# A change to a kernel

A Trainium2 kernel in raw Bass. Each change is traced through the code before it is run; then its result is given, and at the end why.

## The inputs

From the reference program:

~~~python
kernel_name = 'mk_gnn_resnorm_d4_gnn_r32_20a787'
~~~

The reference program's inputs, by name, type and shape:

~~~text
x: float32 [6250, 64]
src: int32 [100000]
dst: int32 [100000]
edge_attr_32: float32 [100000, 32]
edge_type_2: int32 [100000]
L0_gnn_relation_emb: float32 [2, 64]
L0_gnn_att_w: float32 [128, 1]
L0_gnn_att_b: float32 [1]
L0_gnn_W_w: float32 [64, 64]
L0_gnn_W_b: float32 [64]
L1_gnn_W_std: float32 [64, 64]
L1_gnn_a_src_std: float32 [64]
L1_gnn_a_dst_std: float32 [64]
L1_gnn_b_std: float32 [64]
L1_gnn_W_skip: float32 [128, 64]
L1_gnn_a_src_skip: float32 [64]
L1_gnn_a_dst_skip: float32 [64]
L1_gnn_b_skip: float32 [64]
L2_gnn_Wq: float32 [64, 64]
L2_gnn_bq: float32 [64]
L2_gnn_Wk: float32 [64, 64]
L2_gnn_bk: float32 [64]
L2_gnn_Wf: float32 [64, 64]
L2_gnn_bf: float32 [64]
L3_gnn_Wq: float32 [3, 64, 64]
L3_gnn_Wk: float32 [3, 64, 64]
L3_gnn_Wv: float32 [3, 64, 64]
L3_gnn_Wo: float32 [3, 64, 64]
L3_gnn_We: float32 [3, 32, 4]
L3_gnn_Wem: float32 [3, 160, 32]
L3_gnn_bem: float32 [3, 32]
L3_gnn_gn: float32 [3, 64]
L3_gnn_bn: float32 [3, 64]
L3_gnn_ge: float32 [3, 32]
L3_gnn_be: float32 [3, 32]
~~~

## The kernel

This version passes the check below. Parts that the changes do not touch are left out, as marked.

~~~python
from contextlib import ExitStack, contextmanager
import math
import numpy as np
import concourse.bass as bass
from concourse import mybir
F32 = mybir.dt.float32
I32 = mybir.dt.int32
BF16 = mybir.dt.bfloat16
F32R = mybir.dt.float32r
ALU = mybir.AluOpType
ACT = mybir.ActivationFunctionType
AX = mybir.AxisListType
P = 128
N, E, D, DE, NH = 6250, 100000, 64, 32, 4
C = -(-N // P)
NP = P * C
K = 28
# ... lines 18 to 22 left out
REP = 4
# ... lines 24 to 27 left out
class Link:
    def __init__(self, eng, sem, base=0):
        self.eng, self.sem, self.base, self.n = eng, sem, base, 0
# ... lines 31 to 36 left out
class Signals(dict):
    def __init__(self, nc, ctx, prefix, names, pairs):
        self.all = []
        for n in names.split():
            self[n] = ctx.enter_context(nc.semaphore(prefix + n))
            self.all.append(self[n])
        for n in pairs.split():
            self[n] = [ctx.enter_context(nc.semaphore(f"{prefix}{n}{i}")) for i in range(2)]
            self.all += self[n]
# ... lines 46 to 68 left out
class Phase:
    def __init__(self, nc, ctx):
        self.nc, self.ctx, self.opened, self.sems = nc, ctx, ExitStack(), []
# ... lines 72 to 80 left out
    def psum(self, name, shape):
        return self.ctx.enter_context(self.nc.psum_tensor(f"{name}_{self.nc.next_id()}", shape, F32))
# ... lines 83 to 105 left out
    return bass.IndirectOffsetOnAxis(ap=ap, axis=0)
def bc(ap, n):
    return ap.unsqueeze(len(ap.shape)).to_broadcast([*ap.shape, n])
def mid(ap, n):
    return ap.unsqueeze(1).to_broadcast([ap.shape[0], n, ap.shape[1]])
# ... lines 111 to 120 left out
    return (work, later), (halves, dict(pairs=[P, 2, K, P]))
def start(nc, g, a):
    with phase(nc) as ph:
# ... lines 124 to 128 left out
        banks = ph.psum("banks", [P, 8, 512])[:]
        g.key = ph.sbuf("key", [P, KT])
        g.ones = ph.sbuf("ones", [P, P])
        g.before, g.after = ph.sbuf("before", [P, P]), ph.sbuf("after", [P, P])
        ph.now = ph.block(drained=False)
        ready = prepare(nc, g, a, ph, banks, work, halves, later["b_rows"])
        layer0_edges(nc, g, a, ph, banks, later, ready)
def prepare(nc, g, a, ph, banks, tiles, halves, b_rows):
# ... lines 137 to 164 left out
    ps_hist, ps_cum, ps_tot, ps_w = (banks[:, i] for i in range(2, 6))
# ... lines 166 to 186 left out
    def _(act):
        act.wait_ge(s["zeros_set"], 1)
        act.dma_start(g.d_b64[0:EP, :].rearrange("(p k) w -> p (k w)", p=P).rearrange("p (r x) -> p r x", x=1568),
                      mid(zeros[:], KT * D // 1568)).then_inc(s["b_zeroed"], 16)
        for r in range(REP):
            act.dma_start(g.d_acc[r][0:2 * NP, :].rearrange("(p k) w -> p (k w)", p=P)
                          .rearrange("p (r x) -> p r x", x=1568),
                          mid(zeros[:], 2 * C * D // 1568)).then_inc(s["acc_zeroed"], 16)
# ... lines 195 to 209 left out
    def _(gp):
        gp.iota(iota_i[:], [[1, P]], base=0, channel_multiplier=0).then_inc(s["pool_link"], 1)
        gp.iota(pcol_i[:], [[0, 1]], base=0, channel_multiplier=1).then_inc(s["pool_link"], 1)
        gp.iota(ncol_i[:], [[P, C]], base=0, channel_multiplier=1).then_inc(s["pool_link"], 1)
        gp.iota(row_i[:], [[1, C]], base=0, channel_multiplier=C).then_inc(s["pool_link"], 1)
        gp.iota(kpos, [[1, KT]], base=0, channel_multiplier=KT).then_inc(s["pool_link"], 1)
# ... lines 216 to 221 left out
    def _(v):
        link = Link(v, s["dve_link"])
# ... lines 224 to 238 left out
        with v.Fori(0, LOOPS) as t:
            for b in range(2):
                cols = bass.ds((2 * t + b) * K, K)
# ... lines 242 to 256 left out
        nc.vector.tensor_copy(sums[:, 0], count[:]).then_inc(s["ready"], 1)
# ... lines 258 to 283 left out
        for part, ids in enumerate((hi_f, lo_f)):
# ... lines 285 to 312 left out
        nc.vector.tensor_scalar(bnd[:, 5:6], bnd[:, 4:5], -1.0, BIG, ALU.add, ALU.mult).then_inc(s["ready"], 1)
# ... lines 314 to 318 left out
    def _(pe):
# ... lines 320 to 332 left out
        pe.wait_ge(s["ready"], 1)
# ... lines 334 to 340 left out
        pe.wait_ge(s["ready"], 2)
# ... lines 342 to 347 left out
def layer0_edges(nc, g, a, ph, banks, tiles, ready):
# ... lines 349 to 351 left out
    SG_BANKS = len(SG)
# ... lines 353 to 368 left out
    dot = ph.sbuf("dot", [P, C])
    prime = ph.sbuf("prime", [1, 2 * REP])
    ps_key, ps_sum, ps_same = (banks[:, 0], banks[:, 1]), banks[:, 2:2 + SG_BANKS], (banks[:, 6], banks[:, 7])
# ... lines 372 to 376 left out
    def _(sp):
# ... lines 378 to 380 left out
        with sp.Fori(0, LOOPS) as t:
            for b in range(2):
                cols = bass.ds((2 * t + b) * K, K)
                sp.wait_ge(s["b_turned"], 2 * t + b + 1)
                sp.dma_start(b_rows[:, 1 - b], edge_rows_after(g.d_b64, K)[:, cols, :]).then_inc(s["b_loaded"][1 - b], 16)
    @block.vector
    def _(v):
        nc.vector.memset(ps_same[0][:, 0:MASK_ROWS * K], 0.0)
        nc.vector.memset(mask_rows(ps_same[1])[:, :, 0:1], 0.0).then_inc(s["zeros_set"], 1)
# ... lines 390 to 405 left out
        with v.Fori(0, LOOPS) as t:
            for b in range(2):
                chunk = 2 * t + b
                link = Link(v, s["dve_link"], chunk * LINKS)
                cols = bass.ds(chunk * K, K)
                v.wait_ge(s["pairs_used"][b], t + 1)
                nc.vector.tensor_copy(key_f[:, b], g.key[:, cols]).then_inc(s["keys_f"], 1)
                v.wait_ge(s["keys_f"], chunk + 1)
                for i, (k0, k1) in enumerate(KG):
                    v.wait_ge(s["keys_turned"], len(KG) * chunk + i + 1)
                    pr = nc.vector.tensor_tensor(
                        pairs[:, b, k0:k1, :], ps_key[i % 2][:].rearrange("p (k e) -> p k e", e=P),
                        bc(key_f[:, b, k0:k1], P), ALU.is_equal)
# ... lines 419 to 421 left out
                link(nc.vector.scalar_tensor_tensor(first, g.seed[:, 0:D], g.same[:, bass.ds(chunk * K, 1)], first,
                                                    ALU.mult, ALU.add))
                for f0, f1 in SPREAD:
                    part = flat(b_f[:, b, f0:f1, :])
                    last = nc.vector.tensor_tensor_scan(part, ps_same[b][:, 0:MASK_ROWS * K], part, 0.0,
                                                        ALU.mult, ALU.add)
                last.then_inc(s["spread_done"][b], 1)
                v.wait_ge(s["spread_done"][b], t + 1)
# ... lines 430 to 432 left out
                for k0, k1 in KG:
                    last = nc.vector.tensor_tensor(earlier[:, k0:k1, :], pairs[:, b, k0:k1, :],
                                                   mid(g.after[:], k1 - k0), ALU.mult)
# ... lines 436 to 445 left out
    def _(pe):
        for b in range(2):
            pe.sem_inc(s["pairs_used"][b], 1)
        with pe.Fori(0, LOOPS) as t:
            for b in range(2):
# ... lines 451 to 461 left out
                pe.wait_ge(s["spread_done"][b], t + 1)
# ... lines 463 to 469 left out
    def _(act):
        act.sem_inc(s["sums_copied"], 1)
        act.sem_inc(s["b_turned"], 1)
        def turn_b(chunk, b, loads):
            nc.scalar.copy(mask_rows(ps_same[b])[:, :, 1:], mid(g.same[:, bass.ds(chunk * K + 1, K - 1)], MASK_ROWS))
# ... lines 475 to 479 left out
        act.wait_ge(ready["first_rows"], 16 * K)
# ... lines 481 to 493 left out
    def _(gp):
# ... lines 495 to 497 left out
        gp.wait_ge(ready["b_zeroed"], 16)
        gp.wait_ge(ready["firsts_ready"], 1)
        gp.wait_ge(ready["loaded"], 16 * 7)
# ... lines 501 to 503 left out
        gp.wait_ge(ready["acc_zeroed"], 16 * 2 * REP)
# ... lines 505 to 517 left out
                                          compute_op=ALU.add).then_inc(added[b][r], 16)
        for r in range(REP):
            for b in range(2):
                gp.wait_ge(added[b][r], 16 * (PER * LOOPS + 1))
        gp.wait_ge(s["x_spread"], 16 * C)
# ... lines 523 to 529 stand in the diff
KF_RING = 3
AHEAD = 2
# ... lines 532 to 539 stand in the diff
assert SETS * SET == C
def edge_tiles(kind, update=False, clear=None, **_):
    X = COLS.get(kind, 0)
    multi_kind = kind == "multi"
    H = NH if multi_kind else 1
    R = D + 2 * H
    TW = {"gat": D + 2, "dot": 2 * D, "multi": 2 * D + DE if update else 2 * D}[kind]
    BW = {"gat": 1, "dot": D, "multi": D + DE if update else D}[kind]
    EW = DE if kind == "multi" else 1
    tiles = dict(b_f=[P, 2, BW, K], values=[P, 2, R, K], state=[P, K, R], e_rows=[P, 2, K, EW],
                 e_T=[P, K // 4 if kind == "multi" else 1, P], sq=[P, K, EW],
                 zeros=[P, 96])
    tiles.update(mx=[D + H, P + 1], sm=[D + H, P + 1], fac=[D + H, 2, P])
    if kind == "multi":
        tiles.update(em_rows=[P, 1, K, EW], em_out=[P, K, EW])
# ... lines 555 to 565 stand in the diff
        self.keys = ph.sbuf("keys", [P, X, P])
        self.member = ph.sbuf("member", [P, X, SET])
        if self.wide:
            self.hot = ph.sbuf("hot", [P, 2, X // 2, SETS, P], F32R)
            self.pair = ph.sbuf("pair", [P, 2, SETS, KF, SET], F32R)
        else:
            self.hot = ph.sbuf("hot", [P, 2, X, SETS, P], F32R)
            self.pair = g.pair
def step_keys(g, X, step):
    return g.d_key[bass.ds(((step - 1) * PICKED + PICKED - X) * P, X * P)].partition_broadcast(P)
def load_first_keys(nc, g, sp, pk):
    sp.dma_start(pk.keys[:], step_keys(g, pk.X, pk.first + 1)).then_inc(pk.s["keys_loaded"], 16)
def one_hots(nc, g, act, pk, n, place, first=False):
# ... lines 579 to 581 left out
    for j in range(SETS):
        last = nc.scalar.activation(pk.hot[:, place, :, j, :], pk.keys[:], ACT.Abs,
                                    bias=g.row[:, j * SET:j * SET + 1], scale=-1.0)
    last.then_inc(pk.s["hot_link"], 1)
def one_hots_end(nc, act, pk, n, place):
    X = pk.X
    act.wait_ge(pk.s["hot_link"], n)
    for i0, i1 in ((0, X // 2), (X // 2, X)):
        part = pk.hot[:, place, i0:i1].rearrange("p x s e -> p (x s e)")
        last = nc.scalar.activation(part, part, ACT.Relu, bias=1.0, scale=-1.0)
    last.then_inc(pk.s["hot_made"], 1)
def half_hots(nc, g, act, pk, n, m, first=False):
    if not first:
        act.wait_ge(pk.s["cols_done"], pk.X * (n - 2) + 2 * (m + 1))
    act.wait_ge(pk.s["keys_loaded"], 16 * n)
    for j in range(SETS):
        last = nc.scalar.activation(pk.hot[:, m, :, j, :], pk.keys[:, 2 * m:2 * m + 2, :], ACT.Abs,
                                    bias=g.row[:, j * SET:j * SET + 1], scale=-1.0)
    last.then_inc(pk.s["hot_link"], 1)
    act.wait_ge(pk.s["hot_link"], 2 * (n - 1) + m + 1)
    part = pk.hot[:, m].rearrange("p x s e -> p (x s e)")
    nc.scalar.activation(part, part, ACT.Relu, bias=1.0, scale=-1.0).then_inc(pk.s["hot_made"], 1)
def split_set(nc, g, v, pk, j, heads, part):
    link = Link(v, pk.s["pair_link"], j)
    link(nc.vector.tensor_scalar(heads.bitcast(I32), part.bitcast(I32), HIGH, None, ALU.bitwise_and))
    nc.vector.tensor_copy(pk.pair[:, 0, j].rearrange("p w c -> p c w"), heads)
    nc.vector.tensor_tensor(pk.pair[:, 1, j].rearrange("p w c -> p c w"), part, heads,
                            ALU.subtract).then_inc(pk.s["pairs_made"], 1)
    v.wait_ge(pk.s["pairs_made"], j + 1)
# ... lines 611 to 617 stand in the diff
    table = {"gat": g.d_t66, "dot": g.d_t128, "multi": g.d_t160 if update else g.d_t128}[kind]
    TW = table.shape[1]
    v0 = TW - D if kind != "gat" else 0
    k0 = TW - 2 * D
    spread = {"gat": g.d_b1, "dot": g.d_b64, "multi": g.d_b96 if update else g.d_b64}[kind]
    BW = spread.shape[1]
    seed0 = D + 1 if kind == "gat" else 0
    states = g.d_e72 if kind == "multi" else g.d_e66
    multi = kind == "multi"
    EW = DE if multi else 1
    G4 = K // 4
    HALVES = ((0, 4), (4, G4))
    wide_rows = kind != "gat"
    MR = SPREAD_ROWS if wide_rows else 1
    PARTS = 1
    HEAD_ROWS = D // NH
    HF = D // H
    if multi:
        FR = HF // 2
        SCANS = [(h * HF + f, h * HF + f + FR, h * FR) for h in range(H) for f in range(0, HF, FR)]
    else:
# ... lines 639 to 645 stand in the diff
                   "b_loaded b_turned spread_done mask_ready q_first q_done carried em_first em_spread factors_wide states_done states_turned zeros_set "
                   "states_half tails_wide tails_turned join_link tails_shifted tails_exp tails_joined tails_given stored "
                   "first_link",
                   "idx_ready e_loaded gathered rows_used e_ready e_stored em_loaded em_stored", "edge_")
    rows = rows["rows"]
    b_f, values, state, e_rows, e_T, sq, zeros = (tiles[n] for n in "b_f values state e_rows e_T sq zeros".split())
    dot = kind == "dot"
    if dot:
        b_rows = g.h[:, 0:K, :]
        lent = views(flat(g.proj[:]), dict(prod=[P, K, D], found=[P, KF, SET]))
        prod, found = lent["prod"], lent["found"]
    else:
        b_rows, prod = tiles["b_rows"], tiles["prod"]
    idx = ph.sbuf("idx", [P, 2, K], I32)
    given = ph.sbuf("given", [P, FZ])
    carry = ph.sbuf("carry", [P, D]) if kind != "gat" else None
# ... lines 662 to 671 left out
    wide = ph.sbuf("tail_maxima", [P, FZ])
    mx, sm, fac = (tiles[n] for n in "mx sm fac".split())
    if X:
        picks, keys, hot, member = pk.s, pk.keys[:], pk.hot, pk.member
        if not dot:
            found = tiles["found"]
        HB = 2 if dot else 1
        AH, AT = pk.ahead, pk.first
# ... lines 680 to 688 stand in the diff
    weights = ps_w[:, 0:H * K].rearrange("p (h k) -> p h k", k=K)
    keep_z = ps_w[:, H * K:2 * H * K].rearrange("p (h k) -> p h k", k=K)
    keep = flat(ps_keep)[:, 0:(H * FR if multi else FR) * K].rearrange("p (f k) -> p f k", k=K)
    ps_t, ps_b = banks[:, 3, 0:2 * P], banks[:, 3, 2 * P:2 * P + 2 * FZ]
    THIRDS = [(i, q, min(q + 3, G4)) for i, q in enumerate(range(0, G4, 3))]
    def product(i, q0, q1):
        return ps_both[:, i, 0:(q1 - q0) * (16 + P)].rearrange("p (q x) -> p q x", x=16 + P)
    em_rows, em_out = (tiles[n] for n in ("em_rows", "em_out")) if multi else (None, None)
# ... lines 697 to 708 left out
    def _(sp):
        if multi:
            sp.dma_start(w_cat[:], a["w_cat"]).then_inc(s["loaded"], 16)
            if not update:
                sp.dma_start(g.d_em[EP:EP + K, :], g.d_edge[0:K, :]).then_inc(s["em_stored"][1], 16)
            if update:
                sp.dma_start(gs[:], a["e_norm"].partition_broadcast(P)).then_inc(s["loaded"], 16)
        for n in range(2, 2 if not X else 3 if dot else AH + 4):
            sp.wait_ge(picks["hot_made"], HB * (n - 1))
            sp.dma_start(keys, step_keys(g, X, n + AT)).then_inc(picks["keys_loaded"], 16)
        if clear is not None:
            sp.wait_ge(s["zeros_set"], 1)
        sp.wait_ge(ready["spread_done"], 16 * C)
        if update:
# ... lines 723 to 727 left out
        def one(t, b, more):
            chunk = 2 * t + b
            cols = bass.ds(chunk * K, K)
            if multi:
                if update:
                    sp.wait_ge(s["e_stored"][b], 16 * (t + 1))
                sp.sem_inc(s["sp_steps"], 1)
                sp.dma_start(e_rows[:, b], edge_rows(g.d_edge)[:, cols, :]).then_inc(s["e_loaded"][b], 16)
            sp.wait_ge(s["b_turned"], chunk + 2)
            sp.dma_start(b_rows[:], edge_rows_after(spread, 2 * K)[:, cols, :]).then_inc(s["b_loaded"], 16)
            if update:
                sp.sem_inc(s["sp_steps"], 1)
                sp.wait_ge(s["norm_filled"], chunk + 1)
                sp.dma_start(em_rows[:, 0], edge_rows_after(g.d_em, K)[:, cols, :]).then_inc(s["em_loaded"][0], 16)
            if X and more:
                sp.sem_inc(s["sp_steps"], 1)
                if dot:
                    sp.wait_ge(picks["hot_made"], 2 * (chunk + 2))
                    sp.dma_start(keys, step_keys(g, X, chunk + 3 + AT)).then_inc(picks["keys_loaded"], 16)
                else:
                    sp.wait_ge(picks["hot_made"], chunk + AH + 3)
                    sp.dma_start(keys, step_keys(g, X, chunk + AH + 4 + AT)).then_inc(picks["keys_loaded"], 16)
            if clear is not None:
                sp.dma_start(edge_rows(clear)[:, cols, :], mid(zeros[:], K)).then_inc(s["e_stored"][b], 16)
            if kind == "dot":
                sp.dma_start(edge_rows(g.d_edge)[:, cols, :],
                             edge_rows(a["edge_pad"])[:, cols, :]).then_inc(s["e_stored"][b], 16)
        pairs(sp, one)
        if multi and not update:
            sp.wait_ge(s["em_stored"][1], 16)
        if update:
            sp.wait_ge(s["em_loaded"][0], 16 * (CHUNKS + 1))
        if kind == "dot" or clear is not None:
# ... lines 761 to 763 left out
    def _(gp):
        def gather(t, b, columns):
# ... lines 766 to 768 left out
            for k in range(columns):
                gp.indirect_dma_start(rows[:, b, k, :], None, table[:, :],
# ... lines 771 to 777 left out
        gp.wait_ge(ready["spread_done"], 16 * C)
        gp.wait_ge(ready["seeded"], 16)
# ... lines 780 to 782 left out
    def _(act):
# ... lines 784 to 787 left out
        def widen_mask(start):
            nc.scalar.copy(same_w[:, :, 1:], mid(g.same[:, bass.ds(start + 1, K - 1)], MR)).then_inc(s["mask_ready"], 1)
# ... lines 790 to 795 left out
        def save_product(chunk, cols):
# ... lines 797 to 802 left out
            act.dma_start(edge_rows(g.d_em)[:, cols, :], em_out[:]).then_inc(s["em_stored"][0], 16)
# ... lines 804 to 807 left out
        for n in range(2, AH + 3 if X and not dot else 2):
            one_hots(nc, g, act, pk, n, n % 2, n == 2)
            one_hots_end(nc, act, pk, n, n % 2)
        for b in range(2):
            if update:
                act.dma_start(prime[0:1, 2 + b:3 + b], g.d_x[0:1, 0:1]).then_inc(s["e_stored"][b], 16)
        if multi:
            act.dma_start(prime[0:1, 4:5], g.d_x[0:1, 0:1]).then_inc(s["em_stored"][0], 16)
        act.wait_ge(s["state_init"], 1)
        widen_mask(0)
        for b in range(2):
            turn_b(b, b)
        if dot:
            half_hots(nc, g, act, pk, 2, 0)
        def one(t, b, more):
            chunk = 2 * t + b
            cols = bass.ds(chunk * K, K)
# ... lines 825 to 830 stand in the diff
                act.wait_ge(s["pre_ready"], chunk + 1)
                nc.scalar.activation(norm, norm, ACT.Gelu_apprx_tanh).then_inc(s["gelu_done"], 1)
                act.wait_ge(s["centred"], chunk + 1)
                nc.scalar.activation(sq[:], norm, ACT.Square).then_inc(s["squared"], 1)
                act.wait_ge(s["var_ready"], chunk + 1)
# ... lines 836 to 838 left out
                act.dma_start(edge_rows(g.d_edge)[:, cols, :], e_rows[:, b]).then_inc(s["e_stored"][b], 16)
            if wide_rows:
                act.wait_ge(s["q_done"], chunk + 1)
                widen_mask((chunk + 1) * K)
            if multi:
                copy_logits(chunk)
            if X and not dot and more:
# ... lines 846 to 850 left out
            nc.scalar.activation(first_f[:], factors[:, 0, :, 0], ACT.Exp).then_inc(s["exps_done"], 1)
            for h in range(H):
                wide = nc.scalar.activation(keep[:, h * FR:(h + 1) * FR, 1:], mid(factors[:, 0, h, 1:], FR), ACT.Exp)
            wide.then_inc(s["factors_wide"], 1)
            if multi:
# ... lines 856 to 863 stand in the diff
                act.wait_ge(s["spread_done"], (PARTS + 1) * (chunk + 1) + 1)
            if update:
                act.wait_ge(s["em_first"], chunk + 2)
            turn_b(chunk + 2, b)
            act.wait_ge(s["stored"], 16 * (chunk + 1))
# ... lines 869 to 873 left out
            act.dma_start(edge_rows(states)[:, cols, :], state[:]).then_inc(s["stored"], 16)
            if dot and more:
                half_hots(nc, g, act, pk, chunk + 3, 0)
# ... lines 877 to 880 left out
        for b in range(2):
            if update:
                act.wait_ge(s["e_stored"][b], 16 * (LOOPS + 1))
        if multi:
            act.wait_ge(s["em_stored"][0], 16 * (CHUNKS + 1))
    @block.tensor
    def _(pe):
# ... lines 888 to 898 stand in the diff
                                              start=(j, part) == (0, 0), stop=(j, part) == (SETS - 1, 1))
                mm.then_inc(picks["cols_done"], 1)
        def wide_columns(n, first=False):
            for i in range(X):
                pe.wait_ge(picks["hot_made"], 2 * (n - 1) + i // 2 + 1)
                if not first or i >= 2:
                    pe.wait_ge(picks["cols_taken"], X * (n - 1) + i - 1)
                for h in range(2):
                    for j in range(SETS):
                        for part in range(2):
                            mm = nc.tensor.matmul(ps_cols[i][:, h], hot[:, i // 2, i % 2, j, :],
                                                  flat(pk.pair[:, part, j, h * HALF:(h + 1) * HALF, :]),
                                                  start=(j, part) == (0, 0), stop=(j, part) == (SETS - 1, 1))
                mm.then_inc(picks["cols_done"], 1)
        if dot:
            pe.wait_ge(picks["pairs_made"], SETS)
# ... lines 915 to 919 left out
            pe.wait_ge(picks["cols_taken"], X * CHUNKS)
        elif X:
            pe.wait_ge(picks["pairs_made"], SETS)
# ... lines 923 to 928 left out
        def join_tails():
# ... lines 930 to 932 left out
            nc.tensor.transpose(ps_t[0:FZ, 0:P], g.tail[:, 0:FZ], g.ident[:])
            nc.tensor.transpose(ps_t[0:FZ, P:2 * P], wide[:], g.ident[:]).then_inc(s["tails_turned"], 1)
            pe.wait_ge(s["tails_joined"], 1)
            nc.tensor.transpose(ps_b[:, 0:FZ], sm[:, 0:P], g.ident[0:FZ, 0:FZ])
            nc.tensor.transpose(ps_b[:, FZ:2 * FZ], mx[:, 0:P], g.ident[0:FZ, 0:FZ]).then_inc(s["tails_given"], 1)
# ... lines 938 to 940 left out
        pe.wait_ge(s["loaded"], 16 * (2 if update else 1))
# ... lines 942 to 949 left out
        def sums(chunk, b, round_):
# ... lines 951 to 961 left out
            for i, (q0, q1) in enumerate(HALVES):
                mm = nc.tensor.matmul(ps_em[:, i, 0:(q1 - q0) * P], g.ident[:], rows[:, b, 4 * q0:4 * q1, 0:DE],
                                      start=False, stop=True)
            mm.then_inc(s["pre_ready"], 1)
        with pe.Fori(0, LOOPS) as t:
            for b in range(2):
                chunk = 2 * t + b
                if update:
# ... lines 970 to 983 left out
    LINKS = {"gat": 6, "dot": 12, "multi": 17 if update else 11}[kind] + (1 + X if dot else 3 if X else 0)
    @block.vector
    def _(v):
        def wide_take(n, buf, i, link):
            if i == 0:
                link(nc.vector.tensor_tensor(member[:], mid(g.iota[:, 0:SET], X),
                                             bc(g.in_set[:, n + AT - 1, PICKED - X:], SET), ALU.is_equal))
            v.wait_ge(picks["cols_done"], X * (n - 1) + i + 1)
            nc.vector.tensor_tensor(found.rearrange("p (h w) c -> p h w c", h=2),
                                    ps_cols[i].rearrange("p h (w c) -> p h w c", c=SET),
                                    member[:, i].unsqueeze(1).unsqueeze(1).to_broadcast([P, 2, HALF, SET]),
                                    ALU.mult).then_inc(picks["cols_taken"], 1)
            v.wait_ge(picks["cols_taken"], X * (n - 1) + i + 1)
# ... lines 997 to 1003 stand in the diff
                nc.vector.tensor_tensor(found[:, i - i0], ps_cols[i].rearrange("p (w c) -> p w c", c=SET),
                                        mid(member[:, i], TW), ALU.mult).then_inc(picks["cols_taken"], 1)
            v.wait_ge(picks["cols_taken"], X * (n - 1) + i1)
            link(nc.vector.tensor_reduce(rows[:, buf, at + i0:at + i1, :], found[:, 0:i1 - i0], AX.X, ALU.add))
# ... lines 1008 to 1011 left out
        if dot:
            link = Link(v, s["first_link"])
            for i in range(X):
                wide_take(1, 0, i, link)
        if not X or dot:
            v.wait_ge(ready["spread_done"], 16 * C)
            v.wait_ge(ready["seeded"], 16)
        if clear is not None:
            nc.vector.memset(zeros[:], 0.0).then_inc(s["zeros_set"], 1)
        nc.vector.memset(maxima[:], -BIG)
        nc.vector.memset(values[:, 1], 0.0)
        nc.vector.memset(keep[:, :, 0:1], 0.0)
        if multi:
            nc.vector.memset(keep_z[:, :, 0:1], 0.0)
        nc.vector.memset(same_w[:, :, 0:1], 0.0).then_inc(s["state_init"], 1)
        for b in range(2):
            v.sem_inc(s["states_turned"], 1)
        v.sem_inc(s["we_read"], 1)
        v.sem_inc(s["em_copied"], 1)
        v.wait_ge(s["state_init"], 1)
        if update:
            v.wait_ge(s["loaded"], 32)
        def spread_value(chunk, b, start, before):
            v.wait_ge(s["b_turned"], chunk + 1)
            first = b_f[:, b, :, 0]
            nc.vector.scalar_tensor_tensor(first, before, g.same[:, bass.ds(start, 1)], first,
                                           ALU.mult, ALU.add).then_inc(s["spread_done"], 1)
            v.wait_ge(s["spread_done"], 2 * chunk + 1)
            v.wait_ge(s["mask_ready"], chunk + 1)
            part = flat(b_f[:, b])
            nc.vector.tensor_tensor_scan(part, ps_same[:, 0:K], part, 0.0, ALU.mult, ALU.add).then_inc(s["spread_done"], 1)
        def first_q(chunk, b):
            v.wait_ge(s["b_turned"], chunk + 1)
            v.wait_ge(s["carried"], chunk + 1)
            first = b_f[:, b, 0:D, 0]
            nc.vector.scalar_tensor_tensor(first, carry[:], g.same[:, bass.ds(chunk * K, 1)], first,
                                           ALU.mult, ALU.add).then_inc(s["q_first"], 1)
            v.wait_ge(s["q_first"], chunk + 1)
            v.wait_ge(s["mask_ready"], chunk + 1)
        def spread_q(b, i):
            for f0 in range(0, HEAD_ROWS, MR):
                last = nc.vector.tensor_tensor_scan(ps_q[:, f0 * K:(f0 + MR) * K], ps_same[:, 0:MR * K],
# ... lines 1054 to 1061 left out
        def first_em(chunk, b, before):
            v.wait_ge(s["b_turned"], chunk + 1)
            first = b_f[:, b, D:, 0]
            nc.vector.scalar_tensor_tensor(first, before, g.same[:, bass.ds(chunk * K, 1)], first,
                                           ALU.mult, ALU.add).then_inc(s["em_first"], 1)
        def spread_em(chunk, b):
            v.wait_ge(s["em_first"], chunk + 1)
            v.wait_ge(s["mask_ready"], chunk + 1)
            for f0 in range(D, BW, MR):
                part = flat(b_f[:, b, f0:f0 + MR, :])
                last = nc.vector.tensor_tensor_scan(part, ps_same[:, 0:MR * K], part, 0.0, ALU.mult, ALU.add)
            last.then_inc(s["em_spread"], 1)
        if X and not dot:
            link = Link(v, s["first_link"])
            for n in range(1, AH + 1):
                at = KG - X * (AH + 1 - n)
                take(n, 0, at, 0, EARLY, link)
                take(n, 0, at, EARLY, X, link)
            take(AH + 1, 0, KG, 0, EARLY, link)
            v.wait_ge(ready["spread_done"], 16 * C)
            v.wait_ge(ready["seeded"], 16)
        if wide_rows:
# ... lines 1084 to 1086 left out
        if update:
            first_em(0, 0, g.seed[:, D:BW])
            spread_em(0, 0)
        if X and not dot:
            take(AH + 1, 0, KG, EARLY, X, link)
        def one(t, b, more):
            chunk = 2 * t + b
            link = Link(v, s["dve_link"], chunk * LINKS)
            G, B, V = rows[:, b], b_f[:, b].rearrange("p f k -> p k f"), values[:, b]
            cut_c = g.cut[:, bass.ds(chunk * K, K)]
            if wide_rows:
                first_q(chunk, b)
                link(spread_q(b, 0))
                if update:
                    v.wait_ge(s["em_spread"], chunk + 1)
                    first_em(chunk + 1, 1 - b, b_f[:, b, D:, K - 1])
            else:
                v.wait_ge(s["spread_done"], 2 * (chunk + 1))
            v.wait_ge(s["gathered"][b], 16 * (KG * (t + 1) - (X * AH if X and b == 0 else 0)))
            nc.vector.tensor_copy(idx[:, b], g.src[:, bass.ds((chunk + 2) * K, K)]).then_inc(s["idx_ready"][b], 1)
            if update:
# ... lines 1108 to 1114 left out
                nc.vector.scalar_tensor_tensor(norm, bc(stat[:, 0], DE), -1.0 / DE, norm,
# ... lines 1116 to 1121 left out
                link(nc.vector.tensor_tensor(norm, norm, mid(gs[:, 0], K), ALU.mult))
                v.wait_ge(s["rooted"], chunk + 1)
                link(nc.vector.reciprocal(stat[:, 1], stat[:, 1]))
                link(nc.vector.tensor_tensor(norm, norm, bc(stat[:, 1], DE), ALU.mult))
                nc.vector.tensor_tensor(e, norm, mid(gs[:, 1], K), ALU.add).then_inc(s["e_ready"][b], 1)
            if kind == "gat":
# ... lines 1128 to 1130 left out
            else:
                for i in range(0 if not update else 2, NH):
# ... lines 1133 to 1146 left out
                if kind == "dot":
                    link(nc.vector.scalar_tensor_tensor(logits[:, 0], logits[:, 0], 0.2, logits[:, 0],
                                                        ALU.mult, ALU.max))
                if dot and (more or b == 0):
# ... lines 1151 to 1161 left out
            link(nc.vector.tensor_tensor(factors[:, 0], maxima[:, :, 0:K], mid(cut_c, H), ALU.add))
# ... lines 1163 to 1207 left out
        widen_maxima(nc, wide, values[:, 1, FZ:R, K - 1], D, H).then_inc(s["tails_wide"], 1)
        link = Link(v, s["join_link"])
# ... lines 1210 to 1221 left out
PART_BUFS = 2
TURNS = ((0, 4), (4, GC))
assert C == NG * GC and GC <= 8
def node_tiles(kind, width=D, extra=False, w_o=None, out_w=0, out=None, lent=False, **_):
    R = D + 2 * (NH if kind == "multi" else 1)
    summing = kind == "sum"
    tiles = dict(agg=[P, C, D], part=[P, PART_BUFS if summing else 1, 2, REP, GC * D if summing else 1],
                 st=[P, C, 1 if summing else R], own=[P, 1 if summing else GC, D], tmp=[P, GC, D + 2])
    if lent:
        tiles.update(tmp=[P, GC, KF], out=[P, C, out_w - KF], kf=[P, KF_RING, GC, KF])
# ... lines 1232 to 1237 left out
def nodes(nc, g, ph, banks, turned, tiles, kind, rows=None, bias=None, gelu=False, renew=False, w_o=None, h_norm=None, copy=None,
# ... lines 1239 to 1241 left out
    H = NH if kind == "multi" else 1
    FZ = D + H
    R = FZ + H
    states = g.d_e72 if kind == "multi" else g.d_e66
    gat, multi, summing = kind == "gat", kind == "multi", kind == "sum"
# ... lines 1247 to 1250 left out
    PARTS, BUFS = 2 * REP, PART_BUFS
# ... lines 1252 to 1271 left out
    part, st, own, heads = (tiles[n] for n in "part st own tmp".split())
# ... lines 1273 to 1345 left out
    def _(v):
        link = Link(v, s["dve_link"])
        def join():
# ... lines 1349 to 1358 left out
            nc.vector.tensor_copy(merged[:, FZ:R], both[:, D:FZ]).then_inc(s["scanned"], 1)
# ... lines 1360 to 1365 left out
        def finish(j):
            cols = slice(*groups[j])
            v.wait_ge(s[f"collected{j}"], 16 * (PARTS if summing else GC))
# ... lines 1369 to 1404 left out
            nc.vector.tensor_tensor(fresh[:, cols, :], own[:], mid(bias_sb[:], GC), ALU.add).then_inc(s["summed"], 1)
        def normalise(j, n=0):
            cols = slice(*groups[j])
# ... lines 1408 to 1437 left out
        def split(j):
            v.wait_ge(s["result_copied"], NB * (j + 1))
            part = kf[:, j % KF_RING] if lent else g.proj[:, slice(*groups[j]), :]
# ... lines 1441 to 1459 left out
    def _(act):
# ... lines 1461 to 1463 left out
        def first_hots():
            if pk.wide:
                for m in range(2):
                    half_hots(nc, g, act, pk, 1, m, True)
# ... lines 1468 to 1472 left out
        def functions(j):
            cols = slice(*groups[j])
            if gat:
                act.wait_ge(s["shifted"], j + 1)
                nc.scalar.activation(flat(share[:]), flat(share[:]), ACT.Exp).then_inc(s["exp_done"], 1)
            if gelu:
                act.wait_ge(s["summed"], j + 1)
                nc.scalar.activation(fresh[:, cols, :], fresh[:, cols, :], ACT.Gelu).then_inc(s["gelu_done"], 1)
# ... lines 1481 to 1523 left out
    def _(pe):
# ... lines 1525 to 1528 left out
        for p, (step, j) in enumerate(order):
            src, src_T, w = turned_rows(step, j)
            ready = "summed" if step == "mix" else "normed" if norm else "gelu_done"
            pe.wait_ge(s[ready], j + 1)
# ... lines 1533 to 1559 left out
    def _(gp):
# ... lines 1561 to 1572 left out
        if out_w:
            d, f0, f1 = spread
            for j, (c0, c1) in enumerate(groups):
                gp.wait_ge(s["result_copied"], NB * (j + 1))
                for c in range(c0, c1):
                    gp.indirect_dma_start(d[:, :], offset(g.idx_first[:, c:c + 1]),
                                          out[:, c, f0 - at_out:f1 - at_out], None).then_inc(s["spread_done"], 16)
            tables_stored(gp)
            gp.indirect_dma_start(g.seed[:, 0:seed[1]], None, seed[0][:, :],
                                  offset(g.dst0[:])).then_inc(s["seeded"], 16)
    return dict(s, copied=NB * NG)
def layer(nc, g, node, edge=None):
    with phase(nc) as ph:
        turned, rows = ph.shared("turned", *[f for f, _ in (node_tiles(**node), edge_tiles(**edge) if edge else ({}, {}))])
# ... lines 1587 to 1593 stand in the diff
class Graph:
    pass
def build(nc, a, out):
    g = Graph()
    with ExitStack() as ctx:
        def sb(name, shape, dt=F32):
            return ctx.enter_context(nc.sbuf_tensor(name, shape, dt))
# ... lines 1601 to 1604 left out
        g.ident, g.iota = sb("ident", [P, P]), sb("iota", [P, P])
        g.pcol = sb("pcol", [P, 1])
        g.row = sb("row", [P, C])
        g.same, g.cut = sb("same", [P, KT + 2 * K]), sb("cut", [P, KT])
        g.src = sb("src", [P, KT + 2 * K], I32)
        g.in_set = sb("in_set", [P, STEPS, PICKED])
# ... lines 1611 to 1625 left out
        g.d_key = dram("d_key", [(STEPS + 1) * PICKED * P])
        start(nc, g, a)
        def w_edges(i):
            return {k: a[k][i] for k in ("w_cat", "e_norm")}
        with scratch(nc, "proj", [P, C, D + 2]) as proj:
          g.proj = proj
          with scratch(nc, "pair", [P, 2, SETS, D + 2, SET], F32R) as pair:
            g.pair = pair
# ... lines 1634 to 1640 stand in the diff
                              **dict(gat, weights=g.gat_w[:, 0, :])), dict(kind="gat", clear=g.d_b96, ahead=2))
          layer(nc, g, dict(kind="gat", rows=g.x, bias=a["b_skip"], renew=True, lent=True, weights=a["l2_w"], extra=True,
                            out_w=3 * D, tables=[(g.d_t128, 0, 2 * D), (g.d_q64, 2 * D, 3 * D)],
                            spread=(g.d_b64, 2 * D, 3 * D), seed=(g.d_q64, D)), dict(kind="dot", a=a, ahead=0))
        layer(nc, g, dict(kind="dot", rows=g.x, copy=g.h, weights=a["l3_w0"], extra=True, out_w=192,
                          tables=[(g.d_t128, 0, 128), (g.d_q64, 128, 192)], spread=(g.d_b64, 128, 192),
                          seed=(g.d_q64, D)), dict(kind="multi", a=w_edges(0)))
        with nc.Fori(0, 2) as i:
            layer(nc, g, dict(kind="multi", rows=g.h, w_o=a["w_o"][i], h_norm=a["h_norm"][i], weights=a["l3_w"][i + 1],
                              extra=True, out_w=256, tables=[(g.d_t160, 0, 160), (g.d_q96, 160, 256)],
                              spread=(g.d_b96, 160, 256), seed=(g.d_q96, 96)),
                  dict(kind="multi", a=w_edges(i + 1), update=True))
        layer(nc, g, dict(kind="multi", w_o=a["w_o"][2], h_norm=a["h_norm"][2], store=out))
_OUT = ((N, D), "float32")
def lay_out(x, src, dst, edge_attr_32, edge_type_2, L0_gnn_relation_emb, L0_gnn_att_w, L0_gnn_att_b, L0_gnn_W_w,
# ... lines 1656 to 1687 left out
    return {
# ... lines 1689 to 1695 left out
        "l0_w": np.concatenate([L0_gnn_W_w.T, L0_gnn_W_b[None]]),
# ... lines 1697 to 1701 left out
        "w_o": L3_gnn_Wo, "h_norm": np.stack([L3_gnn_gn, L3_gnn_bn], 1),
# ... lines 1703 to 1715 left out
~~~

## The check

Each version is built for the chip and then run in the instruction-level simulator with its race detector on. The run must end, and the outputs must be finite and agree with the reference within bounds. A version can fail by a data race, a semaphore race, a deadlock, NaN or inf, wrong values, a read of memory that it has not written, or a refusal by the build. The simulator fills memory that was never written with NaN and refuses most reads of bytes that still belong to an earlier tile. The race detector takes semaphore waits and drains, with what follows from them, as order. Queue order serves between TensorE's matmuls and transposes, except in the row-tile case below; on another engine it does not order a compute instruction's write after an earlier compute instruction's read, whatever the distance. It also counts as data races, when nothing orders them, two engines on one PSUM bank and 32-partition quadrant, reads included; two matmuls from different row tiles of one tiling mode into one bank and quadrant; and two Pool instructions in which different Q7 cores both read or both write the same 16 partitions, the cores being counted from each operand's start partition. A wait on an engine's compute instruction covers its earlier compute instructions. Most reads of SBUF or PSUM bytes last written under another tensor's name are refused, padding included.

## Change 1, to the kernel above

~~~diff
--- before.py
+++ after.py
@@ -523,7 +523,8 @@
 NG = 7
 GC = C // NG
 GROUPS = [(j * GC, (j + 1) * GC) for j in range(NG)]
-COLS = {"gat": 7, "dot": 4}
+COLS = {"gat": 8, "dot": 4}
+FIRST_COLS = 7
 PICKED = max(COLS.values())
 HALF = D
 KF = 2 * D
@@ -532,8 +533,7 @@
 STEPS = AHEAD + CHUNKS
 SETS = 7
 SET = C // SETS
-RING = 5
-EARLY = 3
+RING = 6
 HIGH = -4096
 KEYS = (STEPS + 1) * PICKED
 KEY_TURNS = [(r, min(r + P, KEYS)) for r in range(0, KEYS, P)]
@@ -555,11 +555,11 @@
     if kind != "dot":
         tiles.update(b_rows=[P, K, BW], prod=[P, K, D if multi_kind else 1])
     if kind == "gat":
-        tiles.update(found=[P, max(EARLY, X - EARLY), TW, SET])
+        tiles.update(found=[P, X // 2, TW, SET])
     return dict(rows=[P, 2, K, TW]), tiles
 class Picks:
-    def __init__(self, nc, g, ph, kind, ahead):
-        X = self.X = COLS[kind]
+    def __init__(self, nc, g, ph, kind, ahead, cols=None):
+        X = self.X = cols or COLS[kind]
         self.ahead, self.first = ahead, AHEAD - ahead
         self.wide = kind == "dot"
         self.s = ph.signals("hot_link hot_made keys_loaded cols_done cols_taken pair_link pairs_made", prefix="pick_")
@@ -611,7 +611,7 @@
 def widen_maxima(nc, out, maxima, width, heads):
     nc.vector.tensor_copy(out[:, 0:width].rearrange("p (h d) -> p h d", h=heads), bc(maxima, width // heads))
     return nc.vector.tensor_copy(out[:, width:width + heads], maxima)
-def edges(nc, g, ph, banks, rows, tiles, ready, kind, pk=None, a=None, update=False, clear=None, ahead=0):
+def edges(nc, g, ph, banks, rows, tiles, ready, kind, pk=None, a=None, update=False, clear=None, ahead=0, cols=None):
     H = NH if kind == "multi" else 1
     FZ = D + H
     R = FZ + H
@@ -639,7 +639,8 @@
         FR = FZ // 2 + 1
         SCANS = [(0, FR, 0), (FR, FZ, 0)]
     FA = SCANS[len(SCANS) // 2 - 1][1]
-    X = COLS.get(kind, 0)
+    X = pk.X if pk else 0
+    EARLY = X // 2
     KG = K - X
     s = ph.signals("pool_steps sp_steps we_read state_init dve_link logits_done exps_done loaded e_turned e_copied "
                    "we_product we_ready em_copied norm_filled pre_ready gelu_done centred squared var_ready rooted tail_saved "
@@ -680,9 +681,12 @@
         if dot:
             ps_cols = [banks[:, 2 * (i % 2):2 * (i % 2) + 2, 0:SET * HALF] for i in range(X)]
         else:
-            ps_cols = [banks[:, i % RING, 0:SET * TW] for i in range(X)]
+            bank_of = [i if i < RING else i - RING // 2 - 1 for i in range(X)]
+            ps_cols = [banks[:, i, 0:SET * TW] for i in bank_of]
     ps_eT, ps_em, ps_both, ps_same, ps_w, ps_keep = (
         banks[:, 0], banks[:, 1:3], banks[:, 1:4], banks[:, 5, 256:], banks[:, 5], banks[:, 6:8])
+    if kind == "gat":
+        ps_w, ps_same = banks[:, 7, 512 - 2 * K:512 - K], banks[:, 7, 512 - K:]
     ps_q = banks[:, 4, 0:HEAD_ROWS * K]
     q_rows = ps_q.rearrange("p (f k) -> p f k", k=K)
     same_w = ps_same[:, 0:MR * K].rearrange("p (f k) -> p f k", k=K)
@@ -825,6 +829,8 @@
             if not wide_rows:
                 act.wait_ge(s["spread_done"], (PARTS + 1) * (chunk + 1))
                 widen_mask((chunk + 1) * K)
+            if dot and (more or b == 0):
+                half_hots(nc, g, act, pk, chunk + 2, 1)
             if multi and not update:
                 turn_e(chunk)
             if update:
@@ -856,8 +862,6 @@
                 save_product(chunk, cols)
             if X and not dot and more:
                 one_hots_end(nc, act, pk, chunk + AH + 3, (b + AH + 1) % 2)
-            if dot and (more or b == 0):
-                half_hots(nc, g, act, pk, chunk + 2, 1)
             if wide_rows:
                 act.wait_ge(s["q_done"], chunk + 1)
             else:
@@ -888,11 +892,11 @@
         def columns(n, place, first=False):
             pe.wait_ge(picks["hot_made"], n)
             for i in range(X):
-                if i >= RING:
-                    pe.wait_ge(picks["cols_taken"], X * (n - 1) + i - RING + 1)
+                users = [x for x in range(X) if bank_of[x] == bank_of[i]]
+                if i > users[0]:
+                    pe.wait_ge(picks["cols_taken"], X * (n - 1) + users[0] + 1)
                 elif not first:
-                    last_user = max(x for x in range(X) if x % RING == i)
-                    pe.wait_ge(picks["cols_taken"], X * (n - 2) + last_user + 1)
+                    pe.wait_ge(picks["cols_taken"], X * (n - 2) + users[-1] + 1)
                 for j in range(SETS):
                     for part in range(2):
                         mm = nc.tensor.matmul(ps_cols[i], hot[:, place, i, j, :], flat(g.pair[:, part, j]),
@@ -997,7 +1001,7 @@
             link(nc.vector.tensor_reduce(rows[:, buf, KG + i, :], found, AX.X, ALU.add))
         def take(n, buf, at, i0, i1, link):
             if i0 == 0:
-                link(nc.vector.tensor_tensor(member[:], mid(g.iota[:, 0:SET], X), bc(g.in_set[:, n + AT - 1, :], SET),
+                link(nc.vector.tensor_tensor(member[:], mid(g.iota[:, 0:SET], X), bc(g.in_set[:, n + AT - 1, PICKED - X:], SET),
                                              ALU.is_equal))
             for i in range(i0, i1):
                 v.wait_ge(picks["cols_done"], X * (n - 1) + i + 1)
@@ -1587,7 +1591,7 @@
         wide, chunk = ph.shared("wide", *[f for _, f in (node_tiles(**node), edge_tiles(**edge) if edge else ({}, {}))])
         banks = ph.psum("banks", [P, 8, 512])[:]
         ph.now = ph.block()
-        pk = Picks(nc, g, ph, edge["kind"], edge["ahead"]) if edge and edge["kind"] in COLS else None
+        pk = Picks(nc, g, ph, edge["kind"], edge["ahead"], edge.get("cols")) if edge and edge["kind"] in COLS else None
         ready = nodes(nc, g, ph, banks, turned, wide, pk=pk, **node)
         if edge:
             edges(nc, g, ph, banks, rows, chunk, ready, pk=pk, **edge)
@@ -1634,7 +1638,7 @@
             gat = dict(out=proj, out_w=D + 2, from_sbuf=True, tables=[(g.d_t66, 0, D + 2)],
                        spread=(g.d_b1, D + 1, D + 2), seed=(g.d_t66, D + 2))
             std = dict(gat, weights=g.gat_w[0:D, 1, :])
-            layer(nc, g, dict(kind="sum", rows=g.x, w_o=a["l0_w"], **std), dict(kind="gat", ahead=0))
+            layer(nc, g, dict(kind="sum", rows=g.x, w_o=a["l0_w"], **std), dict(kind="gat", ahead=0, cols=FIRST_COLS))
             with nc.Fori(0, 3):
                 layer(nc, g, dict(kind="gat", rows=g.h, bias=a["b_std"], gelu=True, **std), dict(kind="gat", ahead=2))
             layer(nc, g, dict(kind="gat", rows=g.xh, bias=a["b_std"], gelu=True, width=2 * D,
~~~

### Trace

1. Hunks, in the diff's order.
 - `COLS["gat"]` 7→8, so `PICKED` 7→8; `FIRST_COLS = 7`. Touches `d_key`, `in_set`, `keys`, `hot`, `member`.
 - `RING` 5→6 and the global `EARLY` is dropped.
 - `found` becomes `X // 2`.
 - `Picks` and `edges` take `cols`; `X` comes from `pk.X`; `EARLY = X // 2` is local.
 - `bank_of` maps columns to PSUM banks.
 - For gat, `ps_w` and `ps_same` move from bank 5 to bank 7.
 - The dot `half_hots(chunk + 2, 1)` moves up in ACT's step.
 - `columns` waits by bank users.
 - `take` slices `in_set` by `PICKED - X`.
 - Calls pass `cols`.

2. Do `cols` and shapes agree? For X=7, `step_keys` starts at `PICKED - X` = 1 and `in_set[:, ..., 1:]` matches it. `found` is sized from `edge_tiles`, where `COLS` gives 8, so 4 columns; X=7 needs max(3, 4) = 4 and X=8 needs 4. `edge_tiles` swallows `cols` through `**_`. Shapes agree.

3. Row places. AHEAD=2, X=8 gives KG=20; `at = KG - X * (AH + 1 - n)` gives 4, 12, 20 for n=1, 2, 3, none negative. The gather wait, `16 * (KG * (t + 1) - (X * AH ...))`, is 16·4 on the first trip, matching 4 gathered columns if the left-out `gather` call follows X. Links: member plus two reduces is 3, as in `3 if X`.

4. Column banks. X=8: columns 0 to 5 in banks 0 to 5, 6→6-3-1=2, 7→3. Width is `SET * TW` = 7·66 = 462 ≤ 512. At n=1, column 6 waits `cols_taken` 3 and column 7 waits 4; DVE's early part takes 0 to 3, giving 4. At n=2, column 0 waits 1, column 2 waits 7 (column 6 taken), column 3 waits 8, column 5 waits 6. At n=30 the same with 8·28 added. X=7: column 6 waits 3, and EARLY=3 gives 3. Neither order nor progress is broken.

5. Could bank 5 still be in use by the node part when `columns(1)` first writes it? PE waits `pairs_made` at `SETS`, and `split(j)` starts with `v.wait_ge(s["result_copied"], NB * (j + 1))`, so the split follows the copies out of PSUM for every group. That chain closes it for results.

6. The moved `half_hots`, dot, n=chunk+2, m=1. It waits `cols_done` 4·chunk+4, that is every column of step chunk+1, taken by DVE in step chunk-1. Keys: `keys_loaded` 16·(chunk+2); SP issues that load in its step chunk-1 after `hot_made` 2·(chunk+1), raised in ACT's step chunk-1. For chunk=0, SP's prologue load n=2 serves. `hot_link` at chunk 0: two from the first hots, one from n=2 m=0, and this is the fourth; it waits 2·1+1+1=4. At chunk 1 it is the sixth and waits 6. At the last chunk 27 (`b == 1`, not more) it is skipped, as before. No cycle.

7. Now the PSUM move. For gat H=1, FZ=65, `FR = FZ // 2 + 1` = 33. `keep` is `flat(ps_keep)[:, 0:924]` over `banks[:, 6:8]`: bank 6 whole and bank 7 columns 0 to 411. New `ps_w` is bank 7 columns 456 to 483, new `ps_same` 484 to 511. No byte overlaps. Before the change `ps_w` and `ps_same` were in bank 5 and shared no bank with `keep`; now all three share bank 7 on all four quadrants.

8. Disjoint columns do not help: the Trainium skill's PSUM page says that two different engines on one bank × quadrant at once collide, whether or not they touch the same bytes, ScalarE reads against VectorE reads included. So every ACT access of `keep` must be ordered against every DVE access of `weights` and `ps_same`, and every `widen_mask` against DVE's reads of `keep`.

9. Startup: DVE memsets `keep` and `same_w`, then `state_init`; ACT waits `state_init` before `widen_mask(0)`; DVE's scan waits `mask_ready`. Ordered.

10. ACT `widen_mask` in a step against DVE's `keep` scans of the step before: ACT stores `state` between, which needs finished states; the exact wait lies in left-out lines 869-873. A fault here is not shown.

11. ACT's wide exponent, `nc.scalar.activation(keep[:, h * FR:(h + 1) * FR, 1:], ..., ACT.Exp)`, writes 33·27 elements across banks 6 and 7 and only then raises `factors_wide`. The instruction before it, writing `first_f`, already raises `exps_done`. What may DVE do between the two? A separate `exps_done` lets DVE go on with the values while ACT still widens the factors. The value product needs `weights`, which is `ps_w`, now in bank 7. A DVE read of `weights` after `exps_done` and before `factors_wide` is unordered with ACT's `keep` write.

12. The second candidate is `spread_value(chunk + 1, ...)`. Its scan reads `ps_same[:, 0:K]`, waiting only `b_turned`, `spread_done` and `mask_ready`. ACT raises that `mask_ready` by `widen_mask((chunk + 1) * K)` at the start of its step, before the exponents. Nothing in `spread_value` waits for `factors_wide`. After the exponents ACT waits `spread_done` at `(PARTS + 1) * (chunk + 1) + 1`, which is the small first instruction of that `spread_value`, so DVE's work on chunk+1 is expected near ACT's exponents. For chunk 0 ACT waits 3, then turns chunk 2. In the old layout the scan was in bank 5 and the exponent in 6 and 7.

13. The DVE lines that place the weight product (in 1163-1207) and the call (in 1128-1130) are left out, so a preceding wait on `factors_wide` cannot be excluded. The diff adds no wait on DVE or ACT for the new shared bank, though, and the old layout needed none for either pair.

14. Side check: `keep_z = ps_w[:, H * K:2 * H * K]` is now 28:56 of a 28-wide view, outside it. It is used only for multi; if the builder refuses or cannot reshape an empty slice, the build ends there. The printed lines do not decide that.

15. Space: `hot` grows by 2·7·128·4 = 7168 bytes, `keys` by 512, `member` by 28, `in_set` by 120 per partition, about 7.6 KiB; the total cannot be formed.

16. Weighing: steps 2 to 6 close. Step 14 could stop the build, but rests on unseen builder behaviour. The strongest finding is bank 7 shared by ACT's `keep` write and DVE's reads of `weights` and `ps_same`, with two semaphores that look made to overlap exactly these. A PSUM bank conflict in the gat edge loop is the likeliest first failure; a pass would need DVE to wait `factors_wide` before both reads, in lines not printed.

Verdict before the run: it fails with a data race (chance of passing: 35 in 100).

### Result

The version was refused by the build.

~~~text
IndexError: slice (Some(28), Some(56), None) for dimension 1 is out of range [0, 28] for [128, 28]
  line 1717, in kernel: build(nc, aps, out)
  line 1641, in build: layer(nc, g, dict(kind="sum", rows=g.x, w_o=a["l0_w"], **std), dict(kind="gat", ahead=0, cols=FIRST_COLS))
  line 1597, in layer: edges(nc, g, ph, banks, rows, chunk, ready, pk=pk, **edge)
  line 694, in edges: keep_z = ps_w[:, H * K:2 * H * K].rearrange("p (h k) -> p h k", k=K)
~~~

## Trying a fix

Step 14 found this: the slice 28 to 56 of the message is `keep_z`, and 28 is the width of gat's new `ps_w`. One repair is to supply columns for both views; bank 7 still has room for them after `keep` ends at 412.

~~~diff
--- before.py
+++ after.py
@@ -687,5 +687,5 @@
         banks[:, 0], banks[:, 1:3], banks[:, 1:4], banks[:, 5, 256:], banks[:, 5], banks[:, 6:8])
     if kind == "gat":
-        ps_w, ps_same = banks[:, 7, 512 - 2 * K:512 - K], banks[:, 7, 512 - K:]
+        ps_w, ps_same = banks[:, 7, 512 - 3 * K:512 - K], banks[:, 7, 512 - K:]
     ps_q = banks[:, 4, 0:HEAD_ROWS * K]
     q_rows = ps_q.rearrange("p (f k) -> p f k", k=K)
~~~

With `ps_w` at columns 428 to 483, `weights` takes 428 to 455 and `keep_z` 456 to 483, clear of `keep` below 412 and of `ps_same` from 484, so the slice is in range. The risk is what the refusal hid: ACT's wide exponent into bank 7 beside Vector reads of `ps_same` or `weights`, whose order rests on lines that are left out, and the SBUF total. The odds are about even. Chance of passing: 52 in 100.

The patched version failed with a data race.

~~~text
PsumBankConflict: PSUM bank conflict (core 0): DVE READ(banks_1567) and the earlier Activation WRITE(banks_1567) both use PSUM bank 7, partitions 0-31, and nothing orders them: the earlier instruction is Activation instruction #269 and engine DVE is only synchronized with Activation instructions through #268. Two engines may not access one 2048-byte PSUM bank within the same 32-partition quadrant at the same time, reads included and whether or not their bytes overlap (here partitions 0-127 on Activation and 0-127 on DVE): the bank is one single-ported RAM per partition and the hardware does not arbitrate. On trn2 the NEFF runs to completion and NRT reports TRAINIUM_NC_ERROR_TYPE_PSUM_COLLISION (NRT_EXEC_COMPLETED_WITH_ERR, code 1004), a colliding read can return corrupted data and a colliding Activation or DVE write is mostly dropped; measured for every pairing of a PE write, an Activation read or write and a DVE read or write in one block, clean across quadrants and across banks. Order the two with a semaphore wait, or put them on different banks. (neuron-cc's scheduler fences such 
~~~

### A second try, on top of the first

The run shows that the first fault is gone: the build now ends, and a fault which the refusal hid appears. The message, cut at its end, puts a Vector read of bank 7 against Activation instruction #269, a write, with Vector synchronized through #268 only. Likely #268 is the exponent into `first_f`, which raises `exps_done`, and #269 the one into `keep`, which raises `factors_wide` after it. The change moved gat's `ps_w` and `ps_same` from bank 5 into bank 7, where `keep` ends, so a read behind `exps_done` alone, likely of `weights`, can meet the write. One repair is to make `exps_done` cover the bank 7 write. The two exponents stand together with no wait between them, so issuing the wide ones first does it; the Vector waits lie in left-out lines.

~~~diff
--- before.py
+++ after.py
@@ -855,8 +855,8 @@
             if multi:
                 nc.scalar.activation(keep_z[:, :, 1:], factors[:, 0, :, 1:], ACT.Exp)
-            nc.scalar.activation(first_f[:], factors[:, 0, :, 0], ACT.Exp).then_inc(s["exps_done"], 1)
             for h in range(H):
                 wide = nc.scalar.activation(keep[:, h * FR:(h + 1) * FR, 1:], mid(factors[:, 0, h, 1:], FR), ACT.Exp)
             wide.then_inc(s["factors_wide"], 1)
+            nc.scalar.activation(first_f[:], factors[:, 0, :, 0], ACT.Exp).then_inc(s["exps_done"], 1)
             if multi:
                 save_product(chunk, cols)
~~~

A wait on `exps_done` now covers the wide write as well, since a wait on a compute instruction covers the engine's earlier compute instructions; each count stays the same and no wait is added, so no cycle arises. Two risks remain: a Vector scan of `ps_same` issued before its wait on `exps_done` would still meet the write unless Activation waits for that scan first, and a reader of `first_f` that waits only for `factors_wide` would lose its order. Both rest on left-out lines; passing is somewhat likelier than not. Chance of passing: 60 in 100.

The patched version passed the check.

The runs confirm that the refusal is gone, and after the second patch the bank 7 conflict too; the patched version was not run on a chip. That #268 and #269 are these exponents was inferred, and that the read is of `weights` was a guess. The pass fits an ACT order in which the reader's wait covers the wide write, but the Vector waits on `exps_done` are in left-out lines. Neither patch was the only repair: `keep_z` could have been made for multi alone, and Vector could have waited for `factors_wide` before the read, or the views could have stood in different banks. The patch removes the reported conflict, but it orders more than that needs. `exps_done` now comes after the wide exponents for dot and multi too, whose `ps_w` stays in bank 5, apart from `keep`; reordering under `kind == "gat"` alone would spare them.

## Why change 1 failed

One rule decides the refusal, and a second the fault that it hid. A slice must lie within its view, which comes from the first message; before the change `ps_w` was `banks[:, 5]`, 512 columns wide, so the unconditional `keep_z` line stayed inside it for every kind.

The second is the rule of the Trainium skill's PSUM page that step 8 names. Before the change separate banks protected these lines: gat's `weights` and mask were in bank 5 and `keep` in banks 6 and 7, so a Vector read needed no order against the wide exponent.

On a chip. The build refuses this version, so no program exists and nothing reaches a chip.

The trace in hindsight. Step 14 had the exact place and arithmetic, 28:56 of a 28-wide view, and ended with "The printed lines do not decide that". The rule that such a slice is refused stands only in the message, so step 14 was right to leave it open. The false step is the rank that step 16 gave it: a refusal by the build comes before any race, and a possible one should have stood beside the race as the first failure. Step 16 was also too strict in saying that a pass would need Vector to wait for `factors_wide` before both reads. Any wait that orders each read against the wide write serves: one on a later Activation instruction, or one by Activation on a read that comes first. The passing version moves `exps_done` behind the write and adds no wait.

Steps 7, 8 and 11 to 13 named the second fault, and the second run bears out its kind: an Activation write and a Vector read, unordered, in bank 7. The message does not name the views, so it does not tell step 11's read of `weights` from step 12's scan of `ps_same`. The patched version passes with all three views still in bank 7.

To carry over. When a change narrows or moves a view that later lines slice, recompute every slice of that name for each kind, including those whose result is unused there, and rank an out-of-range slice at build above any race. Then check which accesses the old bank had kept apart.
